# A change to a kernel

A Trainium2 kernel in raw Bass. Each change is traced through the code before it is run; then its result is given, and at the end why.

## The inputs

The reference program's inputs, by name, type and shape:

~~~text
x: float32 [16, 128, 128]
cond_1024: float32 [16, 128]
L0_cond_Wx: float32 [128, 512]
L0_cond_Wh: float32 [128, 512]
L0_cond_b: float32 [512]
L0_attn_Wq: float32 [128, 16, 64]
L0_attn_Wkv_down: float32 [128, 32]
L0_attn_Wk_up: float32 [32, 16, 64]
L0_attn_Wv_up: float32 [32, 16, 64]
L0_attn_Wout: float32 [16, 64, 128]
L0_cond2_Wz: float32 [256, 128]
L0_cond2_bz: float32 [128]
L0_cond2_Wr: float32 [256, 128]
L0_cond2_br: float32 [128]
L0_cond2_Wh: float32 [256, 128]
L0_cond2_bh: float32 [128]
L0_cond2_Wp: float32 [128, 128]
L0_cond2_bp: float32 [128]
L0_ffn_gate_w: float32 [8, 128]
L0_ffn_w1: float32 [8, 128, 512]
L0_ffn_b1: float32 [8, 512]
L0_ffn_w2: float32 [8, 512, 128]
L0_ffn_b2: float32 [8, 128]
~~~

## The kernel

This version passes the check below. Parts that the changes do not touch are left out, as marked.

~~~python
import numpy as np
import concourse.bass as bass
from concourse import mybir
from contextlib import ExitStack
B, T, D = 16, 128, 128
H, HD, LD = 16, 64, 32
E, F = 8, 512
GS = 8
TOK = GS * B
NG = T // GS
TB = 16
NBLK = T // TB
HQ = 4
HG = H // HQ
NU = B // 2
FC = F // 128
NEG = -1.0e30
SH = 256.0
SW = 256.0
SP = SH * SW
W1_STEP = (17, 18, 19, 20, 21, 22, 23, 25)
LAG = 29
LAST = T + LAG
O_S, O_T, O_V = 1, 3, 4
O_Q = (0, 8)
O_P = (9, 12)
NVIS = NBLK + 1
WARM_END = 42
TAIL = 149
NHID = 8
UPS = tuple(42 + e for e in range(E))
DOWNS = ((45, "A", (0, 0)), (46, "A", (0, 1)), (47, "A", (1, 0)), (49, "A", (1, 1)), (49, "B", (2, 0)),
         (50, "B", (2, 1)), (50, "B", (3, 0)), (50, "B", (3, 1)), (51, "B", (4, 0)), (51, "B", (4, 1)),
         (52, "B", (5, 0)), (53, "B", (5, 1)), (54, "B", (6, 0)), (57, "B", (6, 1)), (58, "B", (7, 0)), (59, "B", (7, 1)))
def unit_at(k, o):
    q, u = divmod(k - o, TB)
    return NU * (q - 1) + u if u < NU and 1 <= q <= NBLK else None
def half_at(k):
    for h, o in enumerate(O_P):
        q, r = divmod(k - o, TB)
        if r == 0 and 1 <= q <= NBLK:
            return 2 * (q - 1) + h
    return None
def latents_at(k):
    return k // GS - 1 if k % GS == 0 and GS <= k <= T else None
def visit_of(i):
    return (i + 1) // 2, 0 if i == 0 else (i - 1) % 2
def tiles_of(m):
    return [i for i in (2 * m - 1, 2 * m) if 0 <= i < NG]
def route_step(i):
    m, tg = visit_of(i)
    return LAST if i == NG - 1 else TB * m + (38 if i == 2 * m else 30)
def up_step(m, e):
    return LAST + e if m == NVIS - 1 else TB * NBLK + 37 - TB + e if m == NVIS - 2 else TB * m + UPS[e]
def down_groups():
    groups = {}
    for m in range(NVIS):
        n = len(tiles_of(m))
        if m == NVIS - 1:
            for e in range(E):
                groups.setdefault((LAST + 1 + e, "B"), []).append((m, e, 0))
        elif m == NVIS - 2:
            for e in range(E):
                groups.setdefault((up_step(m, e) + 2, "B"), []).extend((m, e, tg) for tg in range(n))
        else:
            for at, slot, (e, tg) in DOWNS:
                if tg < n:
                    groups.setdefault((TB * m + at, slot), []).append((m, e, tg))
    return groups
ROUTES = {route_step(i): i for i in range(NG)}
UP_AT = {}
for _m in range(NVIS):
    for _e in range(E):
        UP_AT.setdefault(up_step(_m, _e), []).append((_m, _e))
DOWN_AT = down_groups()
ORDER = {}
for _at in sorted(DOWN_AT):
    for _d in DOWN_AT[_at]:
        ORDER[_d] = len(ORDER)
STEP_OF = {ORDER[_d]: _at for (_at, _slot), _ds in DOWN_AT.items() for _d in _ds}
STEPS = LAST + 1 + E
def slots_used(m, tg):
    return len([n for n in range(m) if n % 3 == m % 3 and tg < len(tiles_of(n))])
def build(nc, a, out):
    f32 = mybir.dt.float32
    f16 = mybir.dt.float16
    bf16 = mybir.dt.bfloat16
    ALU = mybir.AluOpType
    ACT = mybir.ActivationFunctionType
    AX = mybir.AxisListType
    ctx = ExitStack()
    with ctx:
        def sb(name, shape, dt=f32):
            return ctx.enter_context(nc.sbuf_tensor(name, shape, dt))
        def pb(name, shape, dt=f32):
            return ctx.enter_context(nc.psum_tensor(name, shape, dt))
        def sem(name):
            return ctx.enter_context(nc.semaphore(name))
        ident = sb("ident", [128, 128])
        ident16 = sb("ident16", [128, 128], bf16)
        ind32 = sb("ind32", [128, 512])
        ind = sb("ind", [128, 512], bf16)
        gscale = sb("gscale", [128, 2])
        mask32 = sb("mask32", [128, TB])
        cmask = sb("cmask", [128, 4, TB], bf16)
        bias = sb("bias", [128, 2, 128])
        biasP = sb("biasP", [128, 2, 128], bf16)
        b1 = sb("b1", [128, E, FC])
        b2 = sb("b2", [128, E * D])
        b2P = sb("b2P", [128, E * D], bf16)
        onesP = sb("onesP", [128, 128], bf16)
        still = sb("still", [128, 512], bf16)
        lWx = sb("lWx", [128, 4, 128])
        lWh = sb("lWh", [128, 4, 128])
        lWhi = sb("lWhi", [128, 4, 128], f16)
        lWlo = sb("lWlo", [128, 4, 128], f16)
        Wkvd = sb("Wkvd", [128, HQ, LD])
        Wqkhi = sb("Wqkhi", [128, H * LD], f16)
        Wqklo = sb("Wqklo", [128, H * LD], f16)
        Wkvdhi = sb("Wkvdhi", [128, HQ * LD], f16)
        Wkvdlo = sb("Wkvdlo", [128, HQ * LD], f16)
        Wvo = sb("Wvo", [128, HG, D])
        gWx = sb("gWx", [128, 3, 128])
        gWh = sb("gWh", [128, 3, 128])
        gW1 = sb("gW1", [128, 3, 128])
        gW2 = sb("gW2", [128, 3, 128])
        gWhi = sb("gWhi", [128, 2, 128], f16)
        gWlo = sb("gWlo", [128, 2, 128], f16)
        gWp = sb("gWp", [128, 128])
        gateW = sb("gateW", [128, E])
        tri = sb("tri", [128, E, E])
        w1 = sb("w1", [128, E, F])
        w1hi = sb("w1hi", [128, E, F], f16)
        w1lo = sb("w1lo", [128, E, F], f16)
        w2 = sb("w2", [128, E, FC, D])
        xT = sb("xT", [128, T * B])
        x1T = sb("x1T", [128, T * B])
        h0T = sb("h0T", [128, B])
        hhi = sb("hhi", [128, T + 1, B], f16)
        hlo = sb("hlo", [128, T + 1, B], f16)
        g8 = sb("g8", [128, T + 2, B])
        gp = g8[:, T, :]
        ghi = sb("ghi", [128, T, B], f16)
        glo = sb("glo", [128, T, B], f16)
        lT = sb("lT", [128, 5, B])
        lP = sb("lP", [128, 2, B])
        lC = sb("lC", [128, B])
        oK = sb("oK", [128, B])
        hfull = sb("hfull", [128, B])
        gT = sb("gT", [128, 2, B])
        gRZ = sb("gRZ", [128, 2, B])
        gA = sb("gA", [128, B])
        gB = sb("gB", [128, B])
        gC = sb("gC", [128, B])
        latT = sb("latT", [128, B, T])
        lathi = sb("lathi", [128, B, T], f16)
        latlo = sb("latlo", [128, B, T], f16)
        latN = sb("latN", [128, B, LD + 1])
        qh = sb("qh", [128, 2, 2, B, HG, TB], f16)
        qbd = sb("qbd", [128, 2, 2, 4, HQ, 32], f16)
        mx = sb("mx", [128, 4])
        P = sb("P", [128, 3, 4, 128])
        PTs = sb("PTs", [128, 2, 4, 128])
        rs = sb("rs", [128, 4])
        On = sb("On", [128, 4, LD])
        OT = sb("OT", [128, 2, 4, 4, 32])
        hid = sb("hid", [128, NHID, FC, 2 * TOK])
        early = hid[0:HD, :, :, :].rearrange("p s c t -> p (s c t)")
        WqT = early[:, 0:2048].rearrange("p (h d) -> p h d", h=H)
        Wout = early[:, 2048:4096].rearrange("p (h d) -> p h d", h=H)
        WkT = early[:, 4096:4608].rearrange("p (h c) -> p h c", h=H)
        WvT = early[:, 4608:5120].rearrange("p (h c) -> p h c", h=H)
        lg = sb("lg", [128, E])
        lmax = sb("lmax", [128, 1])
        low = sb("low", [128, E])
        th = sb("th", [128, E])
        eq = sb("eq", [128, E, E])
        gt = sb("gt", [128, E, E])
        rank = sb("rank", [128, E])
        den = sb("den", [128, E])
        ex = sb("ex", [128, E])
        picked = sb("picked", [128, E])
        sums = sb("sums", [128, 4])
        gates = sb("gates", [128, 2, 2, E])
        acc = sb("acc", [128, 3, 2, D])
        pL = pb("pL", [128, 4, GS, B])
        pG = pb("pG", [128, 4, GS, B])
        pS = pb("pS", [128, 512])
        pV = pb("pV", [128, 512])
        pC = pb("pC", [128, 512])
        pH = [pb(f"pH{n}", [128, 512]) for n in range(2)]
        pY = pb("pY", [128, 512])
        loaded_b = sem("loaded_b")
        loaded_i = sem("loaded_i")
        loaded_w = sem("loaded_w")
        loaded_lx = sem("loaded_lx")
        loaded_h = sem("loaded_h")
        loaded_x0 = sem("loaded_x0")
        loaded_x = sem("loaded_x")
        loaded_fold = sem("loaded_fold")
        loaded_att = sem("loaded_att")
        loaded_gru = sem("loaded_gru")
        loaded_b2 = sem("loaded_b2")
        loaded_moe = sem("loaded_moe")
        cleared = sem("cleared")
        set_still = sem("set_still")
        set_bias = sem("set_bias")
# ... lines 208 to 277 left out
        def whole(t):
            return t[tuple(slice(None) for _ in t.shape)]
        GATE = (slice(0, 3), slice(3, 4))
        HALVES = (0.5, 1.0)
        NCLEAR = 10
        PARTS = (0, 64, 96)
        def S_of(L):
            return pS[:, :].rearrange("p (j t) -> p j t", j=4)[:, :, 0:L]
        V_ = pV[:, 0:256].rearrange("p (j c) -> p j c", j=4)
        def seq(t, p, h):
            return t[:, :].rearrange("p (t b) -> p t b", b=B)[:, TB * p:TB * (p + 1), 8 * h:8 * h + 8].rearrange("p t b -> p b t")
        def keys(p):
            return TB * (p + 1)
        @block.sync
        def _(sp):
# ... lines 293 to 309 left out
            for t, name in ((w1, "w1"), (tri, "tri"), (b1, "b1"), (w2, "w2")):
                sp.dma_start(whole(t), a[name]).then_inc(loaded_moe, 16)
            for i in range(NG):
                m, tg = visit_of(i)
                sp.wait_ge(acc_done, ORDER[(m, E - 1, tg)] + 1)
                row = (2 + i) * TOK
                sp.dma_start(out[row:row + TOK, :], acc[:, m % 3, tg, :]).then_inc(stored[2 * (m % 3) + tg], 16)
            for m in range(NVIS - 3, NVIS):
                for tg in range(2):
                    used = slots_used(m, tg) + (tg < len(tiles_of(m)))
                    if used:
                        sp.wait_ge(stored[2 * (m % 3) + tg], 16 * used)
        @block.gpsimd
        def _(pool):
# ... lines 324 to 341 left out
            def split_latents(G):
                c = slice(GS * G, GS * G + GS)
                pool.wait_ge(lat_done, G + 1)
                pool.tensor_copy(lathi[:, :, c], latT[:, :, c]).then_inc(lat_split, 1)
                pool.wait_ge(lat_split, 2 * G + 1)
                pool.tensor_tensor(latlo[:, :, c], latT[:, :, c], lathi[:, :, c], ALU.subtract).then_inc(lat_split, 1)
                pool.wait_ge(lat_split, 2 * G + 2)
# ... lines 349 to 361 left out
            def rank_experts(n):
                pool.wait_ge(r_cmp, 2 * n + 1)
                pool.tensor_tensor(eq[:, :, :], eq[:, :, :], tri[:, :, :], ALU.mult).then_inc(r_rank, 1)
                pool.wait_ge(r_cmp, 2 * n + 2)
                pool.wait_ge(r_rank, 2 * n + 1)
                pool.tensor_tensor(gt[:, :, :], gt[:, :, :], eq[:, :, :], ALU.add).then_inc(r_rank, 1)
                pool.wait_ge(r_rank, 2 * n + 2)
            for k in range(STEPS):
                if latents_at(k) is not None:
                    split_latents(latents_at(k))
                n = unit_at(k, O_S)
                if unit_at(k + 1, O_S) is not None and (n is None or n + 1 != unit_at(k + 1, O_S)):
                    spread_queries(unit_at(k + 1, O_S))
                if unit_at(k + 2, O_S) is not None and unit_at(k + 1, O_S) is not None:
                    spread_queries(unit_at(k + 2, O_S))
                if k in ROUTES:
                    rank_experts(ROUTES[k])
        @block.tensor
        def _(pe):
            def mm(o, lhsT, rhs, start=False, stop=True):
                return nc.tensor.matmul(o, lhsT=lhsT, rhs=rhs, start=start, stop=stop, skip_group_check=True)
            def flat(t):
                return t.rearrange("p a b -> p (a b)")
            def keep_warm(k, n):
                for _ in range(n):
                    mm((pY if k < 5 else pH[1])[:, :], still[:, 0:128], still[:, :], start=True)
            def bank_c(nq, npj, nr):
                if nq:
                    pe.wait_ge(q_lo, 4 * nq)
                if npj:
                    pe.wait_ge(x1_done, npj)
                if nr:
                    pe.wait_ge(r_copy, 2 * nr)
            def before_c(k):
                nq = len([j for j in range(k) if latents_at(j) is not None])
                npj = len([j for j in range(k) if half_at(j) is not None])
                nr = len([j for j in range(k) if j in ROUTES])
                bank_c(nq, npj, nr)
            def l_fill(G):
                if G:
                    pe.wait_ge(l_tanh, GS * G)
                mm(pL[:, :, :, :].rearrange("p g s b -> p (g s b)"), biasP[:, 0, :], ind[:, :], start=True)
                if G == 0:
                    pe.wait_ge(set_lwx, 2)
                    pe.wait_ge(loaded_x0, 16)
                if G == 1:
                    pe.wait_ge(loaded_x, 16)
                for g in range(4):
                    mm(pL[:, g, :, :].rearrange("p s b -> p (s b)"), lWx[:, g, :], xT[:, G * TOK:(G + 1) * TOK])
            def l_step(t):
                s = t % GS
                if t:
                    pe.wait_ge(l_hi, t)
                for g in range(4):
                    mm(pL[:, g, s, :], lWhi[:, g, :], hhi[:, t, :])
                    mm(pL[:, g, s, :], lWlo[:, g, :], hhi[:, t, :])
                if t:
                    pe.wait_ge(l_lo, t)
                for g in range(4):
                    last = mm(pL[:, g, s, :], lWhi[:, g, :], hlo[:, t, :])
                last.then_inc(l_gates, 1)
            def lat_q(G, k):
                hi, lo = (flat(t[:, GS * G + 1:GS * G + GS + 1, :]) for t in (hhi, hlo))
                pe.wait_ge(l_lo, GS * G + GS)
                if G == 0:
                    pe.wait_ge(set_kvd, 2)
                    pe.wait_ge(set_qk, 1)
                    pe.wait_ge(set_qklo, 1)
                n = len([d for (at, slot), ds in DOWN_AT.items() if at < k for d in ds])
                if G:
                    pe.wait_ge(lat_done, G)
                if n:
                    pe.wait_ge(acc_done, n)
                M = pY[:, 3 * TOK:4 * TOK]
# ... lines 436 to 445 left out
            def scores(n):
                p, u = divmod(n, NU)
                L = keys(p)
# ... lines 449 to 455 left out
                for j in range(4):
                    b = 2 * u + j // 2
                    S = S_of(L)[:, j, :]
# ... lines 459 to 462 left out
            def turn_probs(n):
                pe.wait_ge(exp_done, 4 * (n + 1))
                if n:
                    pe.wait_ge(on_done, n)
                for j in range(4):
                    last = nc.tensor.transpose(pV[:, 128 * j:128 * (j + 1)], P[:, n % 3, j, :], ident[:, :])
                last.then_inc(pt_mm, 1)
            def values(n):
                p, u = divmod(n, NU)
                pe.wait_ge(pt_done, n + 1)
                pe.wait_ge(latn_done, p + 1)
                for j in range(4):
                    last = mm(V_[:, j, 0:LD + 1], PTs[:, n % 2, j, :], latN[:, 2 * u + j // 2, :], start=(j == 0))
                last.then_inc(o_mm, 1)
            def project(hh, k):
                pe.wait_ge(ot_done, 4 * (hh + 1))
                if hh == 0:
                    pe.wait_ge(set_vo, 1)
                before_c(k)
                for g in range(HG):
                    o = OT[:, hh % 2, :, :, :].rearrange("p u (b g) (c t) -> p u b g c t", g=2, c=2)[:, :, :, g // 2, g % 2, :]
                    last = mm(pC[:, 0:TOK], Wvo[:, g, :], o.rearrange("p u b t -> p (u b) t"), start=(g == 0))
                last.then_inc(proj_mm, 1)
            def g_fill(G):
                if G == 0:
                    pe.wait_ge(set_gru, 8)
                else:
                    pe.wait_ge(g_c, GS * G)
                pe.wait_ge(x1_done, 2 * (G // 2) + 2)
                mm(pG[:, :, :, :].rearrange("p g s b -> p (g s b)"), biasP[:, 1, :], ind[:, :], start=True)
                for g in range(3):
                    mm(pG[:, g, :, :].rearrange("p s b -> p (s b)"), gWx[:, g, :], x1T[:, G * TOK:(G + 1) * TOK])
# ... lines 495 to 509 left out
            def g_candidate(t):
                pe.wait_ge(g_rh, t + 1)
                W = gW1 if t % 4 == 0 else gW2
                mm(pG[:, 2, t % GS, :], W[:, 2, :], gRZ[:, 0, :]).then_inc(g_cand, 1)
            def g_propagate(t):
                pe.wait_ge(g_h, t + 1)
                mm(pG[:, 3, (t + 1) % GS, :], gWp[:, :], g8[:, t, :]).then_inc(g_prop, 1)
            def route_x(n, k):
                pe.wait_ge(g_h, GS * (n + 1))
                before_c(k)
                mm(pC[:, 0:E], flat(g8[:, GS * n:GS * (n + 1), :]), gateW[:, :], start=True)
                nc.tensor.transpose(pC[:, 128:256], x1T[:, n * TOK:(n + 1) * TOK], ident[:, :]).then_inc(r_mm, 1)
            def expert_up(m, e, cp):
# ... lines 523 to 526 left out
                W = len(tiles) * TOK
# ... lines 528 to 537 left out
            def experts_down(group):
                for at, (m, e, tg) in enumerate(group):
                    n = ORDER[(m, e, tg)]
                    pe.wait_ge(gelu, 4 * (E * m + e + 1))
                    if n == 0:
                        pe.wait_ge(set_b2, 6)
                        pe.wait_ge(set_ones, 4)
                        pe.wait_ge(lat_done, min(NG, STEP_OF[n] // GS))
                    elif at == 0:
                        pe.wait_ge(acc_done, n)
                        pe.wait_ge(lat_done, min(NG, STEP_OF[n] // GS))
                    Y = pY[:, D * at:D * (at + 1)]
                    mm(Y, onesP[:, :], b2P[:, D * e:D * (e + 1)], start=(at == 0))
                    for c in range(FC):
                        last = mm(Y, hid[:, e % NHID, c, TOK * tg:TOK * (tg + 1)], w2[:, e, c, :])
                    last.then_inc(down_mm, 1)
            pe.wait_ge(set_still, 1)
# ... lines 555 to 559 left out
            pe.wait_ge(set_lo, 3)
            for k in range(STEPS):
                t, g = k, k - LAG
                prop = 0 <= g < T - 1 and g % 4 == 3
                if 0 <= g < T:
                    g_step(g)
                if unit_at(k, O_V) is not None:
                    values(unit_at(k, O_V))
                if half_at(k) is not None and k % TB == O_P[1]:
                    project(half_at(k), k)
                if latents_at(k) is not None and k % TB == 0:
                    lat_q(latents_at(k), k)
                if (k, "A") in DOWN_AT:
# ... lines 573 to 577 left out
                if t < T:
                    l_step(t)
                if unit_at(k, O_T) is not None:
                    turn_probs(unit_at(k, O_T))
                for m, e in UP_AT.get(k, []):
                    expert_up(m, e, 0)
                if (g + 1) % GS == 0 and 0 <= g + 1 < T:
                    g_fill((g + 1) // GS)
                if prop and (k, "B") not in DOWN_AT and unit_at(k, O_T) is not None:
                    g_propagate(g)
                    prop = False
                if latents_at(k) is not None and k % TB != 0:
                    lat_q(latents_at(k), k)
                if half_at(k) is not None and k % TB != O_P[1]:
                    project(half_at(k), k)
                if (k, "B") in DOWN_AT:
                    experts_down(DOWN_AT[(k, "B")])
                if prop:
                    g_propagate(g)
                if k in ROUTES:
                    route_x(ROUTES[k], k)
                for m, e in UP_AT.get(k, []):
                    expert_up(m, e, 1)
                if k == 1:
# ... lines 602 to 605 left out
                if k == 2:
# ... lines 607 to 609 left out
                    last.then_inc(fold_vo, 1)
                if t % GS == GS - 1 and t + 1 < T:
                    l_fill((t + 1) // GS)
                if unit_at(k, O_S) is not None:
                    scores(unit_at(k, O_S))
                if k < WARM_END:
                    keep_warm(k, 0 if k in (1, 2) else 2 if k >= LAG else 4)
        @block.scalar
        def _(act):
            A = nc.scalar.activation
            act.dma_start(whole(h0T), a["h0T"]).then_inc(loaded_h, 16)
            act.dma_start(xT[:, 0:TOK], a["xT"][:, 0:TOK]).then_inc(loaded_x0, 16)
            for t, name in ((WqT, "WqT"), (WkT, "WkT"), (WvT, "WvT"), (Wout, "Wout")):
                act.dma_start(t, a[name]).then_inc(loaded_fold, 16)
            act.dma_start(xT[:, TOK:], a["xT"][:, TOK:]).then_inc(loaded_x, 16)
            act.wait_ge(loaded_w, 16)
            for g, half in zip(GATE, HALVES):
                A(lWhi[:, g, :], lWh[:, g, :], ACT.Copy, scale=half * SW).then_inc(set_hi, 1)
            act.wait_ge(loaded_h, 16)
            A(hhi[:, 0, :], h0T[:, :], ACT.Copy, scale=SH).then_inc(set_hi, 1)
            act.wait_ge(loaded_lx, 16)
            for g, half in zip(GATE, HALVES):
                A(lWx[:, g, :], lWx[:, g, :], ACT.Copy, scale=half * SP).then_inc(set_lwx, 1)
            act.wait_ge(cleared, 5)
            def setup(k):
                if k == 2:
                    act.wait_ge(loaded_att, 6 * 16)
                    A(Wkvdhi[:, :], Wkvd[:, :, :].rearrange("p q c -> p (q c)"), ACT.Copy, scale=SW).then_inc(set_kvd, 1)
                    A(ident16[:, :], ident[:, :], ACT.Copy).then_inc(set_mask, 1)
                    act.wait_ge(fold_qk, 1)
                    A(Wqkhi[:, :], pH[0][:, :], ACT.Copy, scale=SW / HD ** 0.5).then_inc(set_qk, 1)
                if k == 3:
                    act.wait_ge(fold_vo, 1)
                    A(Wvo[:, :, :].rearrange("p g d -> p (g d)"), pH[1][:, :], ACT.Copy).then_inc(set_vo, 1)
                if k == 4:
                    act.wait_ge(loaded_gru, 4 * 16)
                    A(gW1[:, :, :], gWh[:, :, :], ACT.Copy, scale=0.5 * SP).then_inc(set_gru, 1)
                if k == 5:
                    A(gW2[:, :, :], gWh[:, :, :], ACT.Copy, scale=0.5 * SW).then_inc(set_gru, 1)
                if k == 6:
                    A(gWx[:, 0:2, :], gWx[:, 0:2, :], ACT.Copy, scale=0.5 * SP).then_inc(set_gru, 1)
                    A(gWx[:, 2, :], gWx[:, 2, :], ACT.Copy, scale=SP).then_inc(set_gru, 1)
                if k == 7:
                    A(gWp[:, :], gWp[:, :], ACT.Copy, scale=SW).then_inc(set_gru, 1)
                    A(gateW[:, :], gateW[:, :], ACT.Copy, scale=1.0 / SH).then_inc(set_gru, 1)
                if k == 9:
                    act.wait_ge(set_gru, 2)
                    A(gWhi[:, :, :], gW2[:, 0:2, :], ACT.Copy).then_inc(set_gru, 1)
                if k in (10, 11):
                    c = slice(512 * (k - 10), 512 * (k - 9))
                    act.wait_ge(loaded_b2, 3 * 16)
                    A(b2P[:, c], b2[:, c], ACT.Copy).then_inc(set_b2, 1)
                if k in (12, 13):
                    c = slice(512 * (k - 12), 512 * (k - 11))
                    act.wait_ge(set_b2lo, k - 11)
                    A(b2P[64:128, c], b2[64:128, c], ACT.Copy).then_inc(set_b2, 1)
                if k in (14, 15):
                    c = slice(512 * (k - 14), 512 * (k - 13))
                    act.wait_ge(set_b2lo, k - 11)
                    A(b2P[96:128, c], b2[96:128, c], ACT.Copy).then_inc(set_b2, 1)
                if k in W1_STEP:
                    e = W1_STEP.index(k)
                    act.wait_ge(loaded_moe, 4 * 16)
                    A(w1hi[:, e, :], w1[:, e, :], ACT.Copy, scale=SW).then_inc(set_w1hi, 1)
                if k == 20:
                    act.wait_ge(loaded_h, 16)
                    A(gp, h0T[:, :], ACT.Copy).then_inc(g_p, 1)
            def q_copy(G):
                par, t0 = (G // 2) % 2, GS * (G % 2)
                act.wait_ge(q_mm, G + 1)
                if G >= 4:
                    act.wait_ge(qbd_done, HQ * NU * (G // 2 - 1))
                A(qh[:, par, 0, :, :, t0:t0 + GS], pC[:, :].rearrange("p (g s b) -> p b g s", g=HG, b=B),
                  ACT.Copy, scale=1.0 / SP).then_inc(q_hi, 1)
            def exps(n, pair):
                L = keys(n // NU)
                act.wait_ge(mx_done, n + 1)
                if n == 0:
                    act.wait_ge(cleared, NCLEAR)
                if n >= 3:
                    act.wait_ge(pt_mm, n - 2)
                for j in (2 * pair, 2 * pair + 1):
                    A(P[:, n % 3, j, 0:L], S_of(L)[:, j, :], ACT.Exp, bias=mx[:, j:j + 1]).then_inc(exp_done, 1)
            def pt_copy(n):
                act.wait_ge(pt_mm, n + 1)
                if n >= 2:
                    act.wait_ge(o_mm, n - 1)
                A(PTs[:, n % 2, :, :].rearrange("p j q -> p (j q)"), pV[:, :], ACT.Copy).then_inc(pt_done, 1)
            def activate(m, e, cp):
                n = 2 * (E * m + e) + cp
                act.wait_ge(up_mm, n + 1)
                if n == 0:
                    act.wait_ge(loaded_moe, 4 * 16)
                if cp == 0 and E * m + e >= NHID:
                    act.wait_ge(down_mm, max(ORDER[(m - 1, e, tg)] for tg in range(len(tiles_of(m - 1)))) + 1)
                W = TOK * len(tiles_of(m))
                for c in range(2):
                    A(hid[:, e % NHID, 2 * cp + c, 0:W], pH[cp][:, 256 * c:256 * c + W], ACT.Gelu,
                      bias=b1[:, e, 2 * cp + c:2 * cp + c + 1], scale=1.0 / SP).then_inc(gelu, 1)
            for k in range(STEPS):
                t, g = k, k - LAG
                if 0 <= g < T:
                    act.wait_ge(g_rz, g + 1)
                    A(gT[:, :, :], pG[:, 0:2, g % GS, :], ACT.Tanh, scale=1.0 / SP).then_inc(g_tanh, 1)
                for m, e in UP_AT.get(k - 1, []):
                    activate(m, e, 0)
                if 0 <= g < T:
                    act.wait_ge(g_cand, g + 1)
                    A(gC[:, :], pG[:, 2, g % GS, :], ACT.Tanh, scale=1.0 / SP).then_inc(g_c, 1)
                if t < T:
                    act.wait_ge(l_gates, t + 1)
                    A(lT[:, 0:4, :], pL[:, :, t % GS, :], ACT.Tanh, scale=1.0 / SP).then_inc(l_tanh, 1)
                if unit_at(k - 1, O_S) is not None:
                    exps(unit_at(k - 1, O_S), 0)
                if t < T:
                    act.wait_ge(l_c, t + 1)
                    A(lC[:, :], lT[:, 4, :], ACT.Tanh, scale=0.5).then_inc(l_tc, 1)
                if unit_at(k - 1, O_S) is not None:
                    exps(unit_at(k - 1, O_S), 1)
                for m, e in UP_AT.get(k - 1, []):
                    activate(m, e, 1)
                setup(k)
                if 0 <= g < T - 1 and g % 4 == 3:
                    act.wait_ge(g_prop, g // 4 + 1)
                    A(gp, pG[:, 3, (g + 1) % GS, :], ACT.Tanh, scale=1.0 / SP).then_inc(g_p, 1)
                if unit_at(k, O_T) is not None:
                    pt_copy(unit_at(k, O_T))
                if latents_at(k) is not None:
                    q_copy(latents_at(k))
                if k in ROUTES:
                    n = ROUTES[k]
                    act.wait_ge(r_low, n + 1)
                    A(th[:, :], low[:, :], ACT.Tanh, scale=0.5).then_inc(r_th, 1)
        @block.vector
        def _(dve):
            V = nc.vector
            V.memset(whole(still), 0.0).then_inc(set_still, 1)
            V.memset(latN[:, :, 0:LD], 0.0)
            dve.wait_ge(loaded_b, 6 * 16)
            for n in range(2):
                V.tensor_scalar(bias[:, n, :], bias[:, n, :], gscale[:, n:n + 1], None, ALU.mult).then_inc(set_bias, 1)
            dve.wait_ge(set_bias, 2)
            V.tensor_copy(whole(biasP), whole(bias)).then_inc(set_bias, 1)
            dve.wait_ge(set_bias, 3)
            V.tensor_tensor(bias[64:128, :, :], bias[64:128, :, :], biasP[64:128, :, :], ALU.subtract).then_inc(set_bias, 1)
            dve.wait_ge(set_bias, 4)
            V.tensor_copy(biasP[64:128, :, :], bias[64:128, :, :]).then_inc(set_bias, 1)
            dve.wait_ge(set_bias, 5)
            V.tensor_tensor(bias[96:128, :, :], bias[96:128, :, :], biasP[96:128, :, :], ALU.subtract).then_inc(set_lo, 1)
            dve.wait_ge(set_lo, 1)
            V.tensor_copy(biasP[96:128, :, :], bias[96:128, :, :]).then_inc(set_bias, 1)
            dve.wait_ge(set_hi, 3)
            for g, half in zip(GATE, HALVES):
                last = V.scalar_tensor_tensor(lWlo[:, g, :], lWh[:, g, :], half * SW, lWhi[:, g, :], ALU.mult, ALU.subtract)
            last.then_inc(set_lo, 1)
            V.scalar_tensor_tensor(hlo[:, 0, :], h0T[:, :], SH, hhi[:, 0, :], ALU.mult, ALU.subtract).then_inc(set_lo, 1)
            def setup(k):
                if k == 3:
                    dve.wait_ge(set_kvd, 1)
                    V.scalar_tensor_tensor(Wkvdlo[:, :], Wkvd[:, :, :].rearrange("p q c -> p (q c)"), SW, Wkvdhi[:, :],
                                           ALU.mult, ALU.subtract).then_inc(set_kvd, 1)
                    dve.wait_ge(set_qk, 1)
                    V.scalar_tensor_tensor(Wqklo[:, :], pH[0][:, :], SW / HD ** 0.5, Wqkhi[:, :],
                                           ALU.mult, ALU.subtract).then_inc(set_qklo, 1)
                if k == 10:
                    dve.wait_ge(set_gru, 7)
                    V.tensor_tensor(gWlo[:, :, :], gW2[:, 0:2, :], gWhi[:, :, :], ALU.subtract).then_inc(set_gru, 1)
                if k in (11, 12):
                    c = slice(512 * (k - 11), 512 * (k - 10))
                    dve.wait_ge(set_b2, k - 10)
                    V.tensor_tensor(b2[64:128, c], b2[64:128, c], b2P[64:128, c], ALU.subtract).then_inc(set_b2lo, 1)
                if k in (13, 14):
                    c = slice(512 * (k - 13), 512 * (k - 12))
                    dve.wait_ge(set_b2, k - 10)
                    V.tensor_tensor(b2[96:128, c], b2[96:128, c], b2P[96:128, c], ALU.subtract).then_inc(set_b2lo, 1)
                if k - 1 in W1_STEP:
                    e = W1_STEP.index(k - 1)
                    dve.wait_ge(set_w1hi, e + 1)
                    V.scalar_tensor_tensor(w1lo[:, e, :], w1[:, e, :], SW, w1hi[:, e, :], ALU.mult, ALU.subtract).then_inc(set_w1, 1)
                if k == 4:
                    V.tensor_copy(cmask[:, :, :], mask32[:, :].unsqueeze(1).to_broadcast([128, 4, TB])).then_inc(set_mask, 1)
            def lat_copy(G):
                dve.wait_ge(lat_mm, G + 1)
                if G == 0:
                    dve.wait_ge(cleared, NCLEAR)
                V.tensor_scalar(latT[:, :, GS * G:GS * G + GS], pY[:, 3 * TOK:4 * TOK].rearrange("p (s b) -> p b s", b=B),
                                1.0 / SP, None, ALU.mult).then_inc(lat_done, 1)
            def q_rest(G):
                par, t0 = (G // 2) % 2, GS * (G % 2)
                dve.wait_ge(q_hi, G + 1)
                for g in range(HG):
                    V.scalar_tensor_tensor(qh[:, par, 1, :, g, t0:t0 + GS],
                                           pC[:, TOK * g:TOK * (g + 1)].rearrange("p (s b) -> p b s", b=B), 1.0 / SP,
                                           qh[:, par, 0, :, g, t0:t0 + GS], ALU.mult, ALU.subtract).then_inc(q_lo, 1)
            def turn_latents(p):
                j = p // 2
                rows = slice(32 * j, 32 * j + 32)
                dve.wait_ge(lat_done, 2 * p + 2)
                if p:
                    dve.wait_ge(o_mm, NU * p)
                V.transpose(latN[rows, :, 0:LD], latT[rows, :, 32 * j:32 * j + 32]).then_inc(latn_done, 1)
            def maximum(n):
                dve.wait_ge(s_mm, n + 1)
                if n:
                    dve.wait_ge(exp_done, 4 * n)
                V.tensor_reduce(mx[:, :], S_of(keys(n // NU)), AX.X, ALU.max, negate=True).then_inc(mx_done, 1)
            def normalise(n):
                dve.wait_ge(o_mm, n + 1)
                V.reciprocal(rs[:, :].unsqueeze(2), V_[:, :, LD:LD + 1]).then_inc(rs_done, 1)
                dve.wait_ge(rs_done, n + 1)
                V.tensor_tensor(On[:, :, :], V_[:, :, 0:LD], rs[:, :].unsqueeze(2).to_broadcast([128, 4, LD]),
                                ALU.mult).then_inc(on_done, 1)
            def turn_values(n):
                hh, u = divmod(n, 4)
                dve.wait_ge(on_done, n + 1)
                if hh >= 2:
                    dve.wait_ge(proj_mm, hh - 1)
                V.transpose(OT[:, hh % 2, u, :, :], On[:, :, :]).then_inc(ot_done, 1)
            def add_x(hh):
                p, h = divmod(hh, 2)
                dve.wait_ge(proj_mm, hh + 1)
                if hh == 0:
                    dve.wait_ge(loaded_x, 16)
                    dve.wait_ge(loaded_x0, 16)
                V.tensor_tensor(seq(x1T, p, h), pC[:, 0:TOK].rearrange("p (b t) -> p b t", b=8), seq(xT, p, h),
                                ALU.add).then_inc(x1_done, 1)
            def route_first(n):
                m, tg = visit_of(n)
                dve.wait_ge(r_mm, n + 1)
                V.tensor_copy(lg[:, :], pC[:, 0:E]).then_inc(r_copy, 1)
                if slots_used(m, tg):
                    dve.wait_ge(stored[2 * (m % 3) + tg], 16 * slots_used(m, tg))
                V.tensor_copy(acc[:, m % 3, tg, :], pC[:, 128:256]).then_inc(r_copy, 1)
                dve.wait_ge(r_copy, 2 * n + 1)
                V.tensor_reduce(lmax[:, :], lg[:, :], AX.X, ALU.max).then_inc(route, 1)
                li, lj = lg[:, :].unsqueeze(2).to_broadcast([128, E, E]), lg[:, :].unsqueeze(1).to_broadcast([128, E, E])
                V.tensor_tensor(eq[:, :, :], lj, li, ALU.is_equal).then_inc(r_cmp, 1)
                V.tensor_tensor(gt[:, :, :], lj, li, ALU.is_gt).then_inc(r_cmp, 1)
                dve.wait_ge(route, 10 * n + 1)
                V.tensor_scalar(low[:, :], lg[:, :], lmax[:, 0:1], None, ALU.subtract).then_inc(r_low, 1)
            def route_rest(n):
                m, tg = visit_of(n)
                at = 10 * n
                dve.wait_ge(r_th, n + 1)
                V.tensor_scalar(den[:, :], th[:, :], -1.0, 1.0, ALU.mult, ALU.add).then_inc(route, 1)
                dve.wait_ge(route, at + 2)
                V.reciprocal(den[:, :], den[:, :]).then_inc(route, 1)
                dve.wait_ge(route, at + 3)
                V.scalar_tensor_tensor(ex[:, :], th[:, :], 1.0, den[:, :], ALU.add, ALU.mult).then_inc(route, 1)
                dve.wait_ge(route, at + 4)
                V.tensor_reduce(sums[:, 0:1], ex[:, :], AX.X, ALU.add).then_inc(route, 1)
                dve.wait_ge(r_rank, 2 * n + 2)
                V.tensor_reduce(rank[:, :], gt[:, :, :], AX.X, ALU.add).then_inc(r_ranked, 1)
                dve.wait_ge(r_ranked, n + 1)
                V.scalar_tensor_tensor(picked[:, :], rank[:, :], 2.0, ex[:, :], ALU.is_lt, ALU.mult).then_inc(route, 1)
                dve.wait_ge(route, at + 6)
                V.tensor_reduce(sums[:, 1:2], picked[:, :], AX.X, ALU.add).then_inc(route, 1)
                dve.wait_ge(route, at + 7)
                V.scalar_tensor_tensor(sums[:, 2:3], sums[:, 0:1], 1.0e-9, sums[:, 1:2], ALU.mult, ALU.add).then_inc(route, 1)
                dve.wait_ge(route, at + 8)
                V.reciprocal(sums[:, 3:4], sums[:, 2:3]).then_inc(route, 1)
                dve.wait_ge(route, at + 9)
                V.tensor_scalar(gates[:, m % 2, tg, :], picked[:, :], sums[:, 3:4], None, ALU.mult).then_inc(route, 1)
            def combine(group):
                dve.wait_ge(down_mm, ORDER[group[-1]] + 1)
                for at, (m, e, tg) in enumerate(group):
                    if e == 0:
                        i = tiles_of(m)[tg]
                        dve.wait_ge(route, 10 * (i + 1))
                        dve.wait_ge(r_copy, 2 * (i + 1))
                    else:
                        dve.wait_ge(acc_done, ORDER[(m, e - 1, tg)] + 1)
                    V.scalar_tensor_tensor(acc[:, m % 3, tg, :], pY[:, D * at:D * (at + 1)], gates[:, m % 2, tg, e:e + 1],
                                           acc[:, m % 3, tg, :], ALU.mult, ALU.add).then_inc(acc_done, 1)
            for k in range(STEPS):
                t, g = k, k - LAG
                if 0 <= g < T:
                    at = T if g % 4 == 0 else g - 1
                    prev, last = g8[:, at, :], T + 1
                    dve.wait_ge(g_tanh, g + 1)
                    V.scalar_tensor_tensor(gRZ[:, :, :], gT[:, :, :], 1.0, g8[:, at:last + 1:last - at, :],
                                           ALU.add, ALU.mult).then_inc(g_rh, 1)
                    V.scalar_tensor_tensor(gA[:, :], gT[:, 1, :], -1.0, prev, ALU.add, ALU.mult).then_inc(g_a, 1)
                if (k - 1, "B") in DOWN_AT and k - 1 < TAIL:
                    combine(DOWN_AT[(k - 1, "B")])
                if unit_at(k - 1, O_S) is not None:
                    maximum(unit_at(k - 1, O_S))
                if 0 <= g < T:
                    dve.wait_ge(g_c, g + 1)
                    V.tensor_tensor(gB[:, :], gRZ[:, 1, :], gC[:, :], ALU.mult).then_inc(g_b, 1)
                    dve.wait_ge(g_b, g + 1)
                    keep = -SH / 2 if g % 4 == 0 else -0.5
                    V.scalar_tensor_tensor(ghi[:, g, :], gA[:, :], keep, gB[:, :], ALU.mult, ALU.add).then_inc(g_hi, 1)
                    V.scalar_tensor_tensor(g8[:, g, :], gA[:, :], keep, gB[:, :], ALU.mult, ALU.add).then_inc(g_h, 1)
                    dve.wait_ge(g_h, g + 1)
                    V.tensor_tensor(glo[:, g, :], g8[:, g, :], ghi[:, g, :], ALU.subtract).then_inc(g_lo, 1)
                if unit_at(k, O_V) is not None:
                    normalise(unit_at(k, O_V))
                if half_at(k) is not None and k % TB == O_P[1]:
                    add_x(half_at(k))
                if t < T:
                    dve.wait_ge(l_tanh, t + 1)
                    V.scalar_tensor_tensor(lP[:, :, :], lT[:, 0:2, :], 1.0, lT[:, 3:5, :], ALU.add, ALU.mult).then_inc(l_mul, 1)
                    V.tensor_scalar(oK[:, :], lT[:, 2, :], SH / 2, SH / 2, ALU.mult, ALU.add)
                    dve.wait_ge(l_mul, t + 1)
                    V.scalar_tensor_tensor(lT[:, 4, :], lP[:, 1, :], 0.5, lP[:, 0, :], ALU.mult, ALU.add).then_inc(l_c, 1)
                if (k, "A") in DOWN_AT:
                    combine(DOWN_AT[(k, "A")])
                if unit_at(k, O_V) is not None:
                    turn_values(unit_at(k, O_V))
                if t < T:
                    dve.wait_ge(l_tc, t + 1)
                    V.tensor_tensor(hhi[:, t + 1, :], oK[:, :], lC[:, :], ALU.mult).then_inc(l_hi, 1)
                    V.tensor_tensor(hfull[:, :], oK[:, :], lC[:, :], ALU.mult).then_inc(l_h, 1)
                    dve.wait_ge(l_h, t + 1)
                    V.tensor_tensor(hlo[:, t + 1, :], hfull[:, :], hhi[:, t + 1, :], ALU.subtract).then_inc(l_lo, 1)
                setup(k)
                if half_at(k) is not None and k % TB != O_P[1]:
                    add_x(half_at(k))
                if latents_at(k) is not None:
                    lat_copy(latents_at(k))
                    q_rest(latents_at(k))
                if k % TB == 1 and TB < k <= T + 1:
                    turn_latents(k // TB - 1)
                if k in ROUTES:
                    route_first(ROUTES[k])
                if k - 1 in ROUTES:
                    route_rest(ROUTES[k - 1])
                if k >= TAIL and (k, "B") in DOWN_AT:
                    combine(DOWN_AT[(k, "B")])
def kernel(**inputs):
    import concourse.bacc as _bacc
    from concourse.bass_utils import run_bass_kernel_spmd as _run
    x = {k: np.asarray(v) for k, v in inputs.items()}
    wq = x["L0_attn_Wq"]
    gz, gr, gh = x["L0_cond2_Wz"], x["L0_cond2_Wr"], x["L0_cond2_Wh"]
    q = np.arange(128) % TB
    cols = np.arange(4 * TOK) // TOK
    arrays = {
        "xT": x["x"].transpose(2, 1, 0).reshape(D, T * B),
        "h0T": x["cond_1024"].T,
        "lWx": x["L0_cond_Wx"].reshape(D, 4, 128),
        "lWh": x["L0_cond_Wh"].reshape(D, 4, 128),
        "bias": np.concatenate([
            x["L0_cond_b"].reshape(4, 1, 128),
            np.stack([x["L0_cond2_br"], x["L0_cond2_bz"], x["L0_cond2_bh"], x["L0_cond2_bp"]]).reshape(4, 1, 128)], axis=1),
        "b1": x["L0_ffn_b1"].reshape(E, FC, 128).transpose(2, 0, 1),
        "b2": x["L0_ffn_b2"],
        "WqT": wq.transpose(2, 1, 0),
        "WkT": x["L0_attn_Wk_up"].transpose(2, 1, 0),
        "WvT": x["L0_attn_Wv_up"].transpose(2, 1, 0),
        "Wout": x["L0_attn_Wout"].transpose(1, 0, 2),
        "Wkvd": x["L0_attn_Wkv_down"],
        "gWx": np.stack([gr[:D], gz[:D], gh[:D]], axis=1),
        "gWh": np.stack([gr[D:], gz[D:], gh[D:]], axis=1),
        "gWp": x["L0_cond2_Wp"],
        "gateW": x["L0_ffn_gate_w"].T,
        "w1": x["L0_ffn_w1"].transpose(1, 0, 2),
        "w2": x["L0_ffn_w2"].reshape(E, FC, 128, D).transpose(2, 0, 1, 3),
        "ident": np.eye(128, dtype=np.float32),
        "ind": (np.arange(12)[:, None] % 4 == cols[None, :]).astype(np.float32),
        "gscale": np.array([[0.5, 0.5], [0.5, 0.5], [0.5, 1.0], [1.0, 1.0]], np.float32) * np.float32(SP),
        "mask": np.where(np.arange(TB)[None, :] > q[:, None], np.float32(NEG), np.float32(0)),
        "tri": np.broadcast_to(np.tril(np.ones((E, E), np.float32), -1), (128, E, E)),
    }
    nc = _bacc.Bacc("TRN2", target_bir_lowering=False, num_devices=1)
    given, aps = {}, {}
    for name, v in arrays.items():
        v = np.ascontiguousarray(v)
        given[f"in_{name}"] = v
        aps[name] = nc.dram_tensor(f"in_{name}", v.shape, mybir.dt.from_np(v.dtype), kind="ExternalInput").ap()
    out = nc.dram_tensor("out", ((NG + 2) * TOK, D), mybir.dt.float32, kind="ExternalOutput").ap()
    build(nc, aps, out)
    r = _run(nc, [given], core_ids=[0])
    got = r.results[0]["out"]
    return got[2 * TOK:].reshape(T, B, D).transpose(1, 0, 2)
~~~

## The check

Each version is built for the chip and then run in the instruction-level simulator with its race detector on. The run must end, and the outputs must be finite and agree with the reference within bounds. A version can fail by a data race, a semaphore race, a deadlock, NaN or inf, wrong values, a read of memory that it has not written, or a refusal by the build. The simulator fills memory that was never written with NaN and refuses most reads of bytes that still belong to an earlier tile.

## Change 1, to the kernel above

~~~diff
--- before.py
+++ after.py
@@ -58,7 +58,7 @@
         n = len(tiles_of(m))
         if m == NVIS - 1:
             for e in range(E):
-                groups.setdefault((LAST + 1 + e, "B"), []).append((m, e, 0))
+                groups[(LAST + 2 + e, "B")] = [(m, e, 0)]
         elif m == NVIS - 2:
             for e in range(E):
                 groups.setdefault((up_step(m, e) + 2, "B"), []).extend((m, e, tg) for tg in range(n))
@@ -78,7 +78,7 @@
     for _d in DOWN_AT[_at]:
         ORDER[_d] = len(ORDER)
 STEP_OF = {ORDER[_d]: _at for (_at, _slot), _ds in DOWN_AT.items() for _d in _ds}
-STEPS = LAST + 1 + E
+STEPS = LAST + 2 + E
 def slots_used(m, tg):
     return len([n for n in range(m) if n % 3 == m % 3 and tg < len(tiles_of(n))])
 def build(nc, a, out):
@@ -736,8 +736,8 @@
                     pt_copy(unit_at(k, O_T))
                 if latents_at(k) is not None:
                     q_copy(latents_at(k))
-                if k in ROUTES:
-                    n = ROUTES[k]
+                if k - 1 in ROUTES:
+                    n = ROUTES[k - 1]
                     act.wait_ge(r_low, n + 1)
                     A(th[:, :], low[:, :], ACT.Tanh, scale=0.5).then_inc(r_th, 1)
         @block.vector
@@ -847,8 +847,7 @@
                 V.tensor_tensor(gt[:, :, :], lj, li, ALU.is_gt).then_inc(r_cmp, 1)
                 dve.wait_ge(route, 10 * n + 1)
                 V.tensor_scalar(low[:, :], lg[:, :], lmax[:, 0:1], None, ALU.subtract).then_inc(r_low, 1)
-            def route_rest(n):
-                m, tg = visit_of(n)
+            def route_soft(n):
                 at = 10 * n
                 dve.wait_ge(r_th, n + 1)
                 V.tensor_scalar(den[:, :], th[:, :], -1.0, 1.0, ALU.mult, ALU.add).then_inc(route, 1)
@@ -856,6 +855,8 @@
                 V.reciprocal(den[:, :], den[:, :]).then_inc(route, 1)
                 dve.wait_ge(route, at + 3)
                 V.scalar_tensor_tensor(ex[:, :], th[:, :], 1.0, den[:, :], ALU.add, ALU.mult).then_inc(route, 1)
+            def route_pick(n):
+                at = 10 * n
                 dve.wait_ge(route, at + 4)
                 V.tensor_reduce(sums[:, 0:1], ex[:, :], AX.X, ALU.add).then_inc(route, 1)
                 dve.wait_ge(r_rank, 2 * n + 2)
@@ -864,6 +865,9 @@
                 V.scalar_tensor_tensor(picked[:, :], rank[:, :], 2.0, ex[:, :], ALU.is_lt, ALU.mult).then_inc(route, 1)
                 dve.wait_ge(route, at + 6)
                 V.tensor_reduce(sums[:, 1:2], picked[:, :], AX.X, ALU.add).then_inc(route, 1)
+            def route_gates(n):
+                m, tg = visit_of(n)
+                at = 10 * n
                 dve.wait_ge(route, at + 7)
                 V.scalar_tensor_tensor(sums[:, 2:3], sums[:, 0:1], 1.0e-9, sums[:, 1:2], ALU.mult, ALU.add).then_inc(route, 1)
                 dve.wait_ge(route, at + 8)
@@ -933,8 +937,14 @@
                     turn_latents(k // TB - 1)
                 if k in ROUTES:
                     route_first(ROUTES[k])
-                if k - 1 in ROUTES:
-                    route_rest(ROUTES[k - 1])
+                if k - 2 in ROUTES:
+                    route_soft(ROUTES[k - 2])
+                for n, part in ((ROUTES.get(k - 3), route_pick), (ROUTES.get(k - 4), route_gates)):
+                    if n is not None and n != NG - 1:
+                        part(n)
+                if k - 2 in ROUTES and ROUTES[k - 2] == NG - 1:
+                    route_pick(NG - 1)
+                    route_gates(NG - 1)
                 if k >= TAIL and (k, "B") in DOWN_AT:
                     combine(DOWN_AT[(k, "B")])
 def kernel(**inputs):
~~~

### Trace

1. The diff, hunk by hunk.
 - `down_groups`: the last visit's groups move from `LAST + 1 + e` to `LAST + 2 + e` and are assigned instead of appended. This touches `pY` columns and `STEP_OF`.
 - `STEPS` grows by one.
 - Scalar: the `th` tanh moves from step `k` in `ROUTES` to one step later (`low`, `th`, `r_low`, `r_th`).
 - Vector: `route_rest` is split into `route_soft`, `route_pick` and `route_gates` (`den`, `ex`, `sums`, `rank`, `picked`, `gates`; semaphores `route`, `r_ranked`).
 - Vector main loop: soft runs at route step + 2, pick at + 3, gates at + 4. The last tile runs all three at + 2.

2. Constants. `LAST` = 128 + 29 = 157 and `NVIS` = 9. `route_step`: tile 0 gives 38, tile 1 gives 16 + 30 = 46, tile 2 gives 16 + 38 = 54, tile 13 (m = 7, tg = 0) gives 112 + 30 = 142, tile 14 (m = 7, tg = 1, `i == 2 * m`) gives 112 + 38 = 150, and tile 15 gives 157. `tiles_of(0)` = [0], `tiles_of(7)` = [13, 14], `tiles_of(8)` = [15].

3. Last-visit groups. Does assignment erase another group? Visit 7 uses `up_step(7, e) + 2`, with `up_step` = 128 + 37 - 16 + e = 149 + e, so steps 151 to 158. Visit 6 ends at 96 + 59 = 155. Visit 8 now takes 159 to 166. Nothing else lies there, so the assignment erases nothing. `STEPS` = 167 runs k to 166, which covers the last group. The up projections of visit 8 run at 157 to 164, their gelus on Scalar at 158 to 165, and their downs at 159 to 166, so each down follows its gelu in step order.

4. `pY` columns. Where visits 6 and 7 share a group, as at 153, it holds (6,6,1), (7,2,0), (7,2,1): three slots, columns 0 to 383. The latents use 384 to 511. No group in the tail exceeds this, and removing (8,0,0) from step 158 shortens that group to two. Columns are sound.

5. Do the `route` counts still add up? `route_first` adds 1 (`lmax`). `route_soft` adds 3 (den, reciprocal, ex), reaching 10n + 4. `route_pick` adds 3 on `route` (sums 0, picked, sums 1), reaching 10n + 7; `rank` uses `r_ranked`. `route_gates` adds 3, reaching 10n + 10. The waits `at + 2`, `at + 3`, `at + 4`, `at + 6` to `at + 9` match those values in order. Each `at` is redefined in its function, and `route_gates` redefines `m, tg`. No name is missing.

6. Can the pieces of two neighbouring tiles interleave? Route steps are 8 apart, then 7 between 150 and 157. Gates come at + 4, so tile n is finished before `route_first(n + 1)`. That function's `dve.wait_ge(route, 10 * n + 1)` for the next tile then needs all of the former increments, which with the `r_th` wait ahead of them orders reuse of `low`; Scalar's `r_low` wait orders reuse of `th`, and the `route` waits order reuse of `ex`. `eq` and `gt` are rewritten after `r_rank` was met by the rank reduction. Scratch reuse closes.

7. Scalar one step later. Tile 0: DVE raises `r_low` to 1 in step 38, Scalar waits for it in step 39, DVE consumes `r_th` in step 40. Tile 15: step 157, then 158, then 159. All lie inside 167 steps, so no cycle arises from this hand-over alone.

8. First consumer of gates, early visits. In `combine`, for `e == 0`: `dve.wait_ge(route, 10 * (i + 1))`. Tile 0 finishes gates at 38 + 4 = 42; (0,0,0) is due in group (45, "A"). Tile 1 finishes at 50, tile 2 at 58; visit 1's (1,0,0) is at 61 and (1,0,1) at 62. Middle visit m = 4: tile 8 routes at 64 + 38 = 102 and finishes at 106, and its first use is at 64 + 46 = 110. Early visits have three steps or more in hand.

9. The same question for visit 7, whose downs are compressed. Its first group is key (151, "B") = (7,0,0), (7,0,1), after any visit 6 entry; visit 6 has entries at 150 and 153, none at 151. On DVE the group is run by `if k >= TAIL and (k, "B") in DOWN_AT: combine(...)`, with `TAIL` = 149, hence at the end of step 151. For (7,0,0), i = 13: `route` ≥ 140; tile 13's gates ran in step 146, so this passes. For (7,0,1), i = 14: `route` ≥ 150.

10. What has DVE issued by then? Tile 14's `route_first` is in step 150 and raises `route` to 141. `route_soft(14)` is in step 152 (`k - 2 in ROUTES`), `route_pick(14)` in step 153 and `route_gates(14)` in step 154. In step 151 `ROUTES.get(148)` and `ROUTES.get(147)` are None, and 149 is not in `ROUTES`. So `route` stands at 141 when the wait for 150 is reached.

11. Could another engine raise `route`? Every printed `.then_inc(route, 1)` is on `V` in the vector block: `lmax`, three in soft, three in pick, three in gates. Nine increments are missing, and all are behind the wait in DVE's own instruction stream. The Trainium skill's big-picture page says each engine has its own instruction stream and program counter, so an instruction behind an unmet wait in that stream is not reached. DVE is stuck in step 151 for ever. In the old order `route_rest(14)` ran in step 151 just before that `combine`, which closed the need; the change moves it past.

12. The others then stall: PE's step-152 down group waits on `acc_done` that DVE never raises, and the sync queue waits for `acc_done` of visit 7 before its stores. Scalar's `th` for tile 14 in step 151 does complete, but nothing reads it.

13. Tile 15 in brief: gates in step 159 precede `combine` of (159, "B") in the same step, so the special case there is sound. It is never reached.

14. Is a fault met earlier? No new operand shape, dtype or memory is used, so no build refusal follows from the printed diff. Steps 38 to 150 reuse scratch under the waits of step 6. `gates[:, m % 2]` is rewritten at the earliest at 16m + 34, after visit m - 2's last combine near 16m + 28. `expert_up`, `g_step`, `lat_q` and `scores` are partly left out, but none can lie between DVE's wait and its own increments.

15. Weighing: the step-151 wait fails on every schedule, since waiter and producer are on one queue in the wrong order. No earlier race or value fault was found. The forecast is a hang in the simulator at DVE's `route` ≥ 150.

Verdict before the run: it deadlocks (chance of passing: 2 in 100).

### Result

The version deadlocked.

~~~text
DeadlockException: Deadlock detected!
simulate(): machine quiescent with 15 timeline(s) still parked — deadlock:
  Core 0: DVE waits for an instruction of its own.
  Core 0: DVE is stuck at I-15059 (EventSemaphore, just before kernel.py:886): route (Sem178) is 141 and must be >= 150. DVE I-15072 (TensorScalarPtr, kernel.py:853) would add 1, but comes 8 instructions after this wait, on the same engine; 18 more instructions would add to it.
  Core 0: ACT is stuck at I-10854 (Activation, kernel.py:718): g_cand (Sem144) is 123 and must be >= 124. PE I-8116 (Matmult, kernel.py:382) would add 1, but PE is stuck at it; 4 more instructions would add to it.
  Core 0: PE is stuck at I-8116 (Matmult, kernel.
~~~

## Trying a fix

Steps 9 to 11 of the trace found this: DVE's `route` is 141 and must be 150, the wait of (7,0,1) in `combine` at step 151; tile 14's nine additions come later on DVE. The message is cut within PE's line. Tile 14 needs all its parts in step 151.

~~~diff
--- before.py
+++ after.py
@@ -938,8 +938,12 @@
                 if k in ROUTES:
                     route_first(ROUTES[k])
-                if k - 2 in ROUTES:
+                if ROUTES.get(k - 1) == NG - 2:
+                    route_soft(NG - 2)
+                    route_pick(NG - 2)
+                    route_gates(NG - 2)
+                if k - 2 in ROUTES and ROUTES[k - 2] != NG - 2:
                     route_soft(ROUTES[k - 2])
                 for n, part in ((ROUTES.get(k - 3), route_pick), (ROUTES.get(k - 4), route_gates)):
-                    if n is not None and n != NG - 1:
+                    if n is not None and n < NG - 2:
                         part(n)
                 if k - 2 in ROUTES and ROUTES[k - 2] == NG - 1:
~~~

Tile 14 then brings `route` to 150 just before `combine` waits for it. Scalar's tanh for it runs in step 151, after `low` of step 150, and none of Scalar's printed waits before it needs the end of DVE's step 151. Pool ranks it in step 150. Both guards keep the parts from running twice. Tiles 0 to 13 and 15 keep the new schedule, with gates before their first use. The left-out PE lines and the moved last visit are the remaining risk. Chance of passing: 92 in 100.

The patched version passed the check.

The run confirms that the order of producers and wait is mended; the patched version was not run on a chip. The patch cures the fault and gives up the spreading over steps for tile 14; its tanh stays one step later. "Tile 14 needs all its parts in step 151" is too strong: `up_step(m, e) + 2` in `down_groups` could be made later instead, appending where visit 8 shares a step. The added block for tile 14 and the two guards stand in one hunk and were tested only together.

## Why change 1 failed

The rule comes from the code and the message: on one in-order engine, a wait must not precede that engine's own increments without which its count cannot be reached. Before the change `route_rest(14)` stood in step 151 ahead of `combine`, and that order within the step was all that protected the wait. A chip would hang too (not run): the Trainium skill's page on debugging hangs names unsatisfiable semaphore waits as a cause.

The trace in hindsight. The forecast of the trace was right; steps 9 to 11 decided it.

Step 12 is false: "PE's step-152 down group waits on `acc_done`". PE is stuck earlier, at I-8116, the matmul that would raise `g_cand` to 124, so g = 123, step 152; likely at its `g_rh` wait of 124. Also false is "the sync queue waits for `acc_done` of visit 7": it is held first at tile 11 of visit 6, as (6,7,0) is due at step 154.

Step 14 is false: "rewritten at the earliest at 16m + 34". For m = 8 `route_gates(15)` is in step 159 = 16m + 31, still after visit 6's last combine in step 155.

Step 11 could count only the printed increments of `route`; the message's count of outstanding ones, nine for tile 14 and ten for tile 15, agrees with it.

To carry over. When work is postponed by whole steps on an in-order engine, recompute for the first, middle and compressed last visits the step of each producer and of the first wait on it, including their order within the same step.
